# A change to a kernel

A Trainium2 kernel in raw Bass. Each change is traced through the code before it is run; then its result is given, and at the end why.

## The inputs

From the reference program:

~~~python
kernel_name = 'mk_seq_postln_d1_jaxref_r2_d9e247'
~~~

The reference program's inputs, by name, type and shape:

~~~text
L0_attn_x: float32 [4, 2048, 512]
L0_attn_time_maa_x: float32 [1, 1, 512]
L0_attn_time_maa_w: float32 [1, 1, 512]
L0_attn_time_maa_k: float32 [1, 1, 512]
L0_attn_time_maa_v: float32 [1, 1, 512]
L0_attn_time_maa_r: float32 [1, 1, 512]
L0_attn_time_maa_g: float32 [1, 1, 512]
L0_attn_maa_w1: float32 [512, 160]
L0_attn_maa_w2: float32 [5, 32, 512]
L0_attn_time_decay: float32 [1, 1, 512]
L0_attn_td_w1: float32 [512, 64]
L0_attn_td_w2: float32 [64, 512]
L0_attn_u: float32 [16, 32]
L0_attn_Wr: float32 [512, 512]
L0_attn_Wk: float32 [512, 512]
L0_attn_Wv: float32 [512, 512]
L0_attn_Wg: float32 [512, 512]
L0_attn_Wo: float32 [512, 512]
L0_attn_ln_g: float32 [512]
L0_attn_ln_b: float32 [512]
L0_ffn_W_fc: float32 [2048, 512]
L0_ffn_ln_w: float32 [2048]
L0_ffn_ln_b: float32 [2048]
L0_ffn_W_proj: float32 [512, 2048]
~~~

## The kernel

This version passes the check below. Parts that the changes do not touch are left out, as marked.

~~~python
from contextlib import ExitStack
import numpy as np
import concourse.bass as bass
from concourse import mybir
F32 = mybir.dt.float32
F16 = mybir.dt.float16
F32R = mybir.dt.float32r
U32 = mybir.dt.uint32
ALU = mybir.AluOpType
ACT = mybir.ActivationFunctionType
AX = mybir.AxisListType
B, T, C = 4, 2048, 512
HEADS, HD = 16, 32
HID = 2048
MIXR, DECR = 32, 64
CH = 64
COLS = B * CH
KC = C // 128
HPG = 128 // HD
MH = HID // 128
TILES = T // CH
PAIRS = B // 2
BLK = 32
# ... lines 24 to 26 left out
LEVELS = (2, 4, 8, 16)
# ... lines 28 to 30 left out
W_R, W_K, W_V, W_G, W_O = range(5)
# ... lines 32 to 34 left out
M_SEQ = ([(f"{m}{g}", "dve") for m in ("mk", "mv", "mr", "mg") for g in range(2)]
         + [("w1a", "tanh"), ("w1b", "tanh"), ("mw0", "dve"), ("mw1", "dve")])
# ... lines 37 to 43 left out
class Ring:
    def __init__(self, seq, depth, filled, emptied, before={}, banks=None):
# ... lines 46 to 48 left out
        self.before = before
        self.banks = banks or [i % depth for i in range(self.n)]
        assert self.n % depth == 0
    def bank(self, name):
        return self.banks[self.names.index(name)]
    def full(self, it, name):
        return it * self.n + self.names.index(name) + 1 + self.before.get("filled", 0)
    def read(self, it, name):
        i = self.names.index(name)
        return it * self.by.count(self.by[i]) + self.by[:i + 1].count(self.by[i]) + self.before.get(self.by[i], 0)
    def wait_free(self, eng, it, name, first):
# ... lines 60 to 63 left out
        before = self.names[i % self.n]
        eng.wait_ge(self.emptied[self.by[i % self.n]], self.read(it if i >= 0 else it - 1, before))
# ... lines 66 to 71 left out
def rwkv_ffn_kernel(nc, x_ch, x_tok, w_all, w1, w2a, w2b, td1, td2, par, wfc, wpj, ffn_wb, c_f32, c_mask, out,
                    tiles=TILES):
    with ExitStack() as ctx:
        def sb(name, shape, dt=F32):
            return ctx.enter_context(nc.sbuf_tensor(name, shape, dt))
        def sem(name):
            return ctx.enter_context(nc.semaphore(name))
        WALL = sb("WALL", [128, 5, KC, C])
        W1 = sb("W1", [128, KC, 5 * MIXR])
# ... lines 81 to 85 left out
        WPJ = sb("WPJ", [128, MH, C], F16)
# ... lines 87 to 92 left out
        IDENT = CF[:, o:o + 128]; o += 128
        BLKMASK = CF[:, o:o + 128]; o += 128
        ONES = CF[:, o:o + 128]; o += 128
        HEAD_MEAN = CF[:, o:o + HPG]; o += HPG
# ... lines 97 to 107 left out
        TMA, TMH = K1[:, 0:COLS], K1[:, COLS:2 * COLS]
        TMB, TMBH = K1[0:MIXR, 2 * COLS:3 * COLS], K1[0:MIXR, 3 * COLS:4 * COLS]
        KT = ARENA1[:, 7168:8192].rearrange("p (q n) -> p q n", q=PAIRS)
        S = ARENA2[:, 0:512].rearrange("p (c b n) -> p c b n", b=B, c=KC)
        XF = [ARENA2[:, 512 + 1024 * i:1536 + 1024 * i] for i in range(2)]
        YSB, YSQ = XF
        KM = ARENA2[:, 2560:3584]
        RM = ARENA2[:, 3584:4608]
        XTOK = KM.rearrange("p (h c) -> p h c", h=PAIRS)
        D = ARENA2[:, 4608:5632]
        G = ARENA2[:, 5632:6656]
        XT = sb("XT", [128, KC * B, CH + 1])
        XX = sb("XX", [128, KC * B, CH])
        MTALL = sb("MT", [128, 5, COLS], F32R)
        MT = [MTALL[:, f, :] for f in range(5)]
        TZ = sb("TZ", [128, 128])[:, :]
        TOT = {1: D}
        for n in (2, 4, 8, 16, 32, 64):
            TOT[n] = sb(f"TOT{n}", [128, KC * COLS // n])[:, :]
        V = sb("V", [128, PAIRS, C])
# ... lines 128 to 138 left out
        GR = sb("GR", [128, 2, 128])
# ... lines 140 to 155 left out
        psP = ctx.enter_context(nc.psum_tensor("psP", [128, 2, 512], F32))
        psW = ctx.enter_context(nc.psum_tensor("psW", [128, 2, 512], F32))
        psX = ctx.enter_context(nc.psum_tensor("psX", [128, 512], F32))
        psY = ctx.enter_context(nc.psum_tensor("psY", [128, 512], F32))
        psF = ctx.enter_context(nc.psum_tensor("psF", [128, 2, 512], F32))
# ... lines 161 to 167 left out
        m_full, m_dve = sem("m_full"), sem("m_read_dve")
        w_full, w_act, w_dve = sem("w_full"), sem("w_read_act"), sem("w_read_dve")
        x_full, x_act, x_dve = sem("x_full"), sem("x_read_act"), sem("x_read_dve")
        tm_first, tm_ready, down_step = sem("tm_first"), sem("tm_ready"), sem("down_step")
# ... lines 172 to 175 left out
        tm_rounded, mt_high, mt_low, w2_split = sem("tm_rounded"), sem("mt_high"), sem("mt_low"), sem("w2_split")
        gate_tanh, d_ready = sem("gate_tanh"), sem("d_ready")
        k1_even, k1_odd = sem("k1_even"), sem("k1_odd")
        rb_act, rb_dve = sem("rb_act"), sem("rb_dve")
        r_scaled, k_scaled, tot_ready = sem("r_scaled"), sem("k_scaled"), sem("tot_ready")
# ... lines 181 to 189 left out
        P = Ring(P_SEQ, 2, p_full, {"act": p_act, "dve": p_dve})
        M = Ring(M_SEQ, 2, m_full, {"dve": m_dve, "tanh": tm_ready}, {"filled": 2, "dve": 2, "tanh": 2})
        M_BANKS = (psX, psY)
        W = Ring(W_SEQ, 2, w_full, {"act": w_act, "dve": w_dve})
        X = Ring(X_SEQ, 1, x_full, {"act": x_act, "dve": x_dve})
        F = Ring(F_SEQ, 2, f_full, {"act": f_act, "stats": f_stats, "product": f_product}, banks=F_BANKS)
        xprev, xcur = XT[:, :, 0:CH], XT[:, :, 1:CH + 1]
        def cc(buf, c):
            return buf[:, c * COLS:(c + 1) * COLS]
        def halves(buf, n):
            v = buf.rearrange("p (q two n) -> p q two n", two=2, n=n)
# ... lines 201 to 203 left out
        def rows(h):
            return slice(HD * h, HD * (h + 1))
        def level_queries(i, n, h):
            return (RB[i % 2][rows(h), :, h, :].rearrange("p c (q n) -> p c q n", n=n),
                    halves(RM[rows(h), :], n)[1].rearrange("p (c q) n -> p c q n", c=KC))
        NPL = len(LEVELS) + 2
# ... lines 210 to 220 left out
        def _(sp):
            for dst, src in ((CF[:, :], c_f32), (CM[:, :], c_mask), (PAR[:, :, :], par), (FWB[:, :, :], ffn_wb)):
                sp.dma_start(dst, src).then_inc(const_in, 16)
# ... lines 224 to 229 left out
            for dst, src in ((W1[:, :, :], w1), (TD1[:, :, :], td1),
                             (TD2[0:DECR, :], td2), (TD2[DECR:2 * DECR, :], td2), (WALL[:, W_K, :, :], w_all[:, W_K, :, :])):
                sp.dma_start(dst, src).then_inc(weights_in, 16)
            for f in range(5):
                for copy in range(4):
                    sp.dma_start(W2RAW[f // 2][rows(copy), f % 2, :], w2a[rows(f), :] if f < 4 else w2b).then_inc(weights_in, 16)
            for w in (W_R, W_G, W_O):
                sp.dma_start(WALL[:, w, :, :], w_all[:, w, :, :]).then_inc(weights_in, 16)
            def tile(it, first, ffn):
# ... lines 239 to 243 left out
                sp.wait_ge(x_full, X.full(it, "kt1"))
# ... lines 245 to 263 left out
        def _(pe):
# ... lines 265 to 268 left out
            pe.matmul(psP[:, 1, 0:1], ONES, SC[:, 9:10], start=True, stop=True).then_inc(su_pe, 1)
            pe.wait_ge(su_dve, 3)
            pe.transpose(psX[0:2, 0:128], SC[:, 10:12], IDENT).then_inc(su_pe, 1)
            pe.wait_ge(su_dve, 4)
            pe.matmul(psY[:, 0:1], ONES[0:2, :], SC[0:2, 14:15], start=True, stop=True)
            pe.matmul(psY[:, 1:2], ONES[0:2, :], SC[0:2, 15:16], start=True, stop=True).then_inc(su_pe, 1)
            def against_second(v):
                for m in range(MH):
                    for part, h in enumerate((VHI, VLO)):
                        mm = pe.matmul(psW[:, v, :], h[:, v, m:m + 1].broadcast_to([128, 128]), WPJ[:, m, :],
                                       start=(m == 0 and part == 0), stop=(m == MH - 1 and part == 1))
                mm.then_inc(su_pe, 1)
            pe.wait_ge(su_dve, 5)
            pe.wait_ge(quantised, 8)
# ... lines 283 to 295 stand in the diff
                pe.wait_ge(mt_low, 10 * (t + 1) + 2 * f + 2)
                lhs, rhs = W2S[:, f, :], MT[f]
                for g in range(2):
                    wait_free(f"{name}{g}")
                    for c in range(2):
                        mm = pe.matmul(M_BANKS[M.bank(f"{name}{g}")][:, COLS * c:COLS * (c + 1)],
# ... lines 302 to 307 stand in the diff
                    M.wait_free(pe, it, name, first)
                def channels(name, w, f, slot, groups=(0, 1)):
                    pe.wait_ge(xf_ready, 5 * it + f + 1)
                    for g in groups:
                        P.wait_free(pe, it, f"{name}{g}", first)
                        for c in range(2):
                            for k in range(KC):
                                mm = pe.matmul(psP[:, P.bank(f"{name}{g}"), COLS * c:COLS * (c + 1)],
                                               WALL[:, w, k, 128 * (2 * g + c):128 * (2 * g + c + 1)], cc(XF[slot], k),
                                               start=(k == 0), stop=(k == KC - 1))
                        mm.then_inc(p_full, 1)
                mix(it - 1, 1, "mk", wait_free)
                pe.wait_ge(xf_ready, 5 * it + 1)
                P.wait_free(pe, it, "td1", first)
                for k in range(KC):
                    for h in range(2):
                        mm = pe.matmul(psP[DECR * h:DECR * (h + 1), P.bank("td1"), 0:128], TD1[:, k, :], cc(XF[1], k)[:, 128 * h:128 * (h + 1)],
                                       start=(k == 0), stop=(k == KC - 1), skip_group_check=True)
                mm.then_inc(p_full, 1)
# ... lines 327 to 329 left out
                pe.wait_ge(p_act, P.read(it, "td1"))
                for h in range(2):
                    P.wait_free(pe, it, f"td2{h}", first)
                for c in range(KC):
                    for h in range(2):
                        r = slice(DECR * h, DECR * (h + 1))
                        mm = pe.matmul(psP[:, P.bank(f"td2{h}"), 128 * c:128 * (c + 1)], TD2[r, 128 * c:128 * (c + 1)], TZ[r, :],
                                       start=True, stop=True)
                        if c == KC - 1:
                            mm.then_inc(p_full, 1)
# ... lines 340 to 346 left out
                for p in range(PAIRS):
                    P.wait_free(pe, it, f"v{p}", first)
                    for k in range(KC):
                        mm = pe.matmul(psP[:, P.bank(f"v{p}"), :], cc(XF[1], k)[:, 128 * p:128 * (p + 1)],
                                       WALL[:, W_V, k, :], start=(k == 0), stop=(k == KC - 1))
                    mm.then_inc(p_full, 1)
# ... lines 353 to 361 left out
                for p in range(PAIRS):
# ... lines 363 to 366 left out
                    for c in range(KC):
                        for q in range(4):
                            o = 128 * p + BLK * q
                            mm = pe.matmul(psW[BLK * q:BLK * (q + 1), W.bank(name), 128 * c:128 * (c + 1)],
                                           cc(K1, c)[:, o:o + BLK], RB[p][:, c, :, BLK * q:BLK * (q + 1)],
                                           start=True, stop=True, skip_group_check=True)
                    mm.then_inc(w_full, 1)
# ... lines 374 to 376 left out
                for i, n in enumerate(LEVELS):
                    name = f"l{n}"
                    W.wait_free(pe, it, name, first)
                    pe.wait_ge(k_scaled, NPL * it + i + 1)
                    pe.wait_ge(rb_act, 7 * it + i + 3)
                    pe.wait_ge(rb_dve, 7 * it + i + 3)
                    for c in range(KC):
                        for q in range(8):
                            o = 256 * (q // 4) + 64 * c
                            mm = pe.matmul(psW[BLK * (q % 4):BLK * (q % 4 + 1), W.bank(name), o:o + 64],
                                           cc(KM, c)[:, BLK * q:BLK * (q + 1)],
                                           RB[RB_SEQ[name]][:, c, :, 16 * q:16 * (q + 1)],
                                           start=True, stop=True, skip_group_check=True)
                    mm.then_inc(w_full, 1)
                    if ffn:
                        ffn.down(0, i)
                pe.wait_ge(k_scaled, NPL * it + 5)
                pe.wait_ge(rb_act, 7 * it + 7)
                pe.wait_ge(rb_dve, 7 * it + 7)
                for p in range(PAIRS):
                    name = f"l32_{p}"
                    W.wait_free(pe, it, name, first)
                    for c in range(KC):
                        for h in range(2):
                            b = 2 * p + h
                            mm = pe.matmul(psW[64 * h:64 * h + BLK, W.bank(name), 128 * c:128 * (c + 1)],
                                           cc(KM, c)[:, CH * b:CH * b + BLK], RB[0][:, c, :, BLK * b:BLK * (b + 1)],
                                           start=True, stop=True, skip_group_check=True)
                    mm.then_inc(w_full, 1)
                if ffn:
                    ffn.stats(0)
                def keys(p):
                    X.wait_free(pe, it, f"kt{p}", first)
                    for c in range(KC):
                        mm = pe.transpose(psX[:, 128 * c:128 * (c + 1)], cc(KM, c)[:, 128 * p:128 * (p + 1)], IDENT)
                    mm.then_inc(x_full, 1)
                def from_state(p):
# ... lines 414 to 416 left out
                    elif not first:
                        pe.wait_ge(x_dve, X.read(it - 1, "kv1"))
                    for c in range(KC):
                        for h in range(2):
                            b = 2 * p + h
                            for g in range(HPG):
                                pe.matmul(psY[rows(g), 128 * c + CH * h:128 * c + CH * (h + 1)], S[rows(g), c, b, :],
                                          cc(RM, c)[rows(g), CH * b:CH * (b + 1)], start=(c == 0 and h == 0), stop=False,
                                          skip_group_check=True)
                def from_chunk(p):
# ... lines 427 to 429 left out
                    pe.wait_ge(w_act, W.read(it, f"l32_{p}"))
                    for c in range(KC):
                        for h in range(HPG):
                            mm = pe.matmul(psY[rows(h), 128 * c:128 * (c + 1)], V[:, p, 128 * c + HD * h:128 * c + HD * (h + 1)],
                                           AB[:, HPG * c + h, :], start=False, stop=True, skip_group_check=True)
                    mm.then_inc(y_full, 1)
                pe.wait_ge(m_dve, M.read(it, "mg1"))
                pe.wait_ge(k_scaled, NPL * it + 6)
                keys(0)
                pe.wait_ge(su_pool, 2)
                pe.wait_ge(r_scaled, NPL * it + 6)
                pe.wait_ge(p_act, P.read(it, "v1"))
# ... lines 442 to 450 left out
                def values(p):
                    for c in range(KC):
                        for h in range(2):
                            r = slice(CH * h, CH * (h + 1))
                            o = BLK * (PAIRS * c + p)
                            for g in range(HPG):
                                n = slice(128 * c + HD * g, 128 * c + HD * (g + 1))
                                mm = pe.matmul((psX, psY)[h][rows(g), o:o + HD], KT[r, p, n], V[r, p, n],
                                               start=True, stop=True, skip_group_check=True)
                            if p == PAIRS - 1 and c == KC - 1:
                                mm.then_inc(x_full, 1)
                pe.wait_ge(su_pool, 2)
                pe.wait_ge(x_act, X.read(it, "kt1"))
# ... lines 464 to 470 left out
                for p in range(PAIRS):
                    for c in range(KC):
                        o = HEADS * p + HPG * c
                        mm = pe.matmul(psP[:, P.bank("var"), o:o + HPG], cc(YSQ, c)[:, 128 * p:128 * (p + 1)], HEAD_MEAN,
                                       start=True, stop=True, skip_group_check=True)
                mm.then_inc(p_full, 1)
                if ffn:
                    ffn.up(1, 3)
                    ffn.down(1, 0)
                    ffn.down(1, 1)
                    ffn.down(1, 2)
                pe.wait_ge(rs_inv, 2 * it + 2)
                for g in range(2):
                    P.wait_free(pe, it, f"rb{g}", first)
                    for c in range(2):
                        for p in range(PAIRS):
                            mm = pe.transpose(psP[:, P.bank(f"rb{g}"), COLS * c + 128 * p:COLS * c + 128 * (p + 1)],
                                              RSX[:, p, 128 * (2 * g + c):128 * (2 * g + c + 1)], IDENT)
# ... lines 489 to 497 stand in the diff
                    for k in range(KC):
                        mm = pe.matmul(psP[:, P.bank(f"wo{p}"), :], cc(YSB, k)[:, 128 * p:128 * (p + 1)], WALL[:, W_O, k, :],
                                       start=(k == 0), stop=(k == KC - 1))
                    mm.then_inc(p_full, 1)
                    if p == 0:
                        mix(it, 0, "mw", wait_free)
                if ffn:
                    ffn.stats(1)
            def feed_forward(j, before):
                first = before is None
                def tokens():
                    for p in range(PAIRS):
                        pe.wait_ge(x1_ready, 2 * j + p + 1)
                        W.wait_free(pe, j, f"xt{p}", first)
                        for c in range(KC):
                            mm = pe.transpose(psW[:, W.bank(f"xt{p}"), 128 * c:128 * (c + 1)], X1[:, p, 128 * c:128 * (c + 1)], IDENT)
                        mm.then_inc(w_full, 1)
                def up(p, g):
                    if g == 0:
                        pe.wait_ge(w_dve, W.read(j, f"xt{p}"))
                    name = f"fc{g}_{p}"
                    F.wait_free(pe, j, name, first)
                    for m in range(4):
                        for k in range(KC):
                            for part, x in enumerate((XHI, XLO)):
                                mm = pe.matmul(psF[:, F.bank(name), 128 * m:128 * (m + 1)],
                                               WFC[:, k, 128 * (4 * g + m):128 * (4 * g + m + 1)], x[:, p, k, :],
                                               start=(k == 0 and part == 0), stop=(k == KC - 1 and part == 1))
                    mm.then_inc(f_full, 1)
                def stats(p):
                    pe.wait_ge(sums_folded, 2 * (PAIRS * j + p) + 2)
                    F.wait_free(pe, j, f"st_{p}", first)
                    for i in range(2):
                        mm = pe.matmul(psF[:, F.bank(f"st_{p}"), i:i + 1], GR[:, i, :], ONES[:, 0:1], start=True, stop=True)
                    mm.then_inc(f_full, 1)
                def down(j, p, part):
# ... lines 534 to 536 left out
                    for m in range(MH // 4 * part, MH // 4 * (part + 1)):
                        for h in (HHI, HLO):
                            mm = pe.matmul(psF[:, F.bank(f"pj_{p}"), :], h[:, m, :], WPJ[:, m, :],
                                           start=(m == 0 and h is HHI), stop=(m == MH - 1 and h is HLO))
                    mm.then_inc(f_full if part == 3 else down_step, 1)
                def alone():
                    late()
                    tokens()
                    for p in range(PAIRS):
                        for g in range(4):
                            up(p, g)
                        for part in range(4):
                            down(j, p, part)
                        stats(p)
                def late():
                    if not first:
                        down(before, 1, 3)
                return FeedForward(tokens=tokens, up=up, stats=stats, down=lambda p, part: down(j, p, part), late=late, alone=alone)
            over_tiles(pe, tile, feed_forward)
        @block.scalar
# ... lines 557 to 577 stand in the diff
                if not first:
                    act.wait_ge(tot_ready, NPL * it)
                    act.wait_ge(r_scaled, NPL * it)
                    act.wait_ge(k_scaled, NPL * it)
                for g in range(2):
                    act.wait_ge(p_full, P.full(it, f"td2{g}"))
                    for k in range(KC):
                        e = act.activation(cc(D, k)[:, 128 * g:128 * (g + 1)], psP[:, P.bank(f"td2{g}"), 128 * k:128 * (k + 1)], ACT.Exp,
                                           bias=PAR[:, k, DECAY:DECAY + 1])
                    e.then_inc(p_act, 1)
                act.wait_ge(p_act, P.read(it, "td21"))
                act.activation(D, D, ACT.Exp, scale=-1.0).then_inc(d_ready, 1)
                if ffn:
                    ffn.tokens()
                if not first:
                    act.wait_ge(x_full, X.full(it - 1, "kv1"))
                    act.wait_ge(p_dve, P.read(it - 1, "wo1"))
                act.wait_ge(mt_low, 10 * (it + 1))
                for g in range(2):
                    act.wait_ge(p_full, P.full(it, f"k{g}"))
                    src = psP[:, P.bank(f"k{g}"), :]
                    copy(halves(K1[:, 512 * g:512 * (g + 1)], 1)[0], halves(src, 1)[0]).then_inc(k1_even, 1)
                    copy(KM[:, 512 * g:512 * (g + 1)], src).then_inc(p_act, 1)
                for p in range(PAIRS):
                    act.wait_ge(p_full, P.full(it, f"v{p}"))
                    if ffn and p == 0:
                        ffn.up(0, 0)
                    copy(V[:, p, :], psP[:, P.bank(f"v{p}"), :]).then_inc(p_act, 1)
                for g in range(2):
                    act.wait_ge(p_full, P.full(it, f"r{g}"))
                    if ffn and g == 0:
                        ffn.up(0, 1)
                    copy(RM[:, 512 * g:512 * (g + 1)], psP[:, P.bank(f"r{g}"), :]).then_inc(p_act, 1)
                act.wait_ge(p_act, P.read(it, "r1"))
                for p in range(PAIRS):
                    if not first:
                        act.wait_ge(w_full, W.full(it - 1, "l32_1" if p == 0 else "l16"))
                    for h in range(HPG):
                        e = copy(RB[p][rows(h), :, h, 1:128:2],
                                 RM[rows(h), :].rearrange("p (c t) -> p c t", c=KC)[:, :, 128 * p + 1:128 * (p + 1):2])
# ... lines 618 to 620 left out
                def gate(g):
                    act.wait_ge(p_full, P.full(it, f"g{g}"))
                    act.activation(G[:, 512 * g:512 * (g + 1)], psP[:, P.bank(f"g{g}"), :], ACT.Tanh, scale=0.5).then_inc(gate_tanh, 1)
# ... lines 624 to 626 left out
                for i, n in enumerate(LEVELS + (BLK,)):
                    act.wait_ge(r_scaled, NPL * it + i + 1)
                    act.wait_ge(w_full, W.full(it, W_SEQ[i][0]))
                    for h in range(HPG - 1):
                        dst, src = level_queries(i, n, h)
                        e = copy(dst, src)
# ... lines 633 to 637 left out
                def matrices(p):
                    if not first or p:
                        act.wait_ge(y_full, 2 * it + p)
                    if p == 0:
                        act.wait_ge(w_dve, W.read(it, "l16"))
                    for q in range(3 if p else 4):
                        r = slice(BLK * q, BLK * (q + 1))
                        e = copy(AB[r, :, BLK * q:BLK * (q + 1)],
                                 A[r, 512 * p:512 * (p + 1)].rearrange("p (h t) -> p h t", h=HEADS))
                    e.then_inc(ab_diag, 1)
                    act.wait_ge(w_full, W.full(it, f"l32_{p}"))
                    for h in range(2):
                        r = slice(64 * h, 64 * h + BLK)
                        e = copy(AB[r, :, 64 * h + BLK:64 * h + 2 * BLK],
                                 psW[r, W.bank(f"l32_{p}"), :].rearrange("p (h t) -> p h t", h=HEADS))
# ... lines 653 to 658 left out
                for q in range(PAIRS):
                    act.wait_ge(x_full, X.full(it, f"kt{q}"))
                    copy(KT[:, q, :], psX[:, :]).then_inc(x_act, 1)
                matrices(1)
                squares(0)
                if ffn:
                    ffn.up(1, 0)
                squares(1)
                if ffn:
                    for g in range(1, 4):
                        ffn.up(1, g)
                act.wait_ge(p_full, P.full(it, "var"))
                act.activation(RS[:, :, :, :], psP[:, P.bank("var"), 0:PAIRS * HEADS].rearrange("p (q c h) -> p q c h", q=PAIRS, c=KC),
                               ACT.Sqrt, bias=EPS[:, 0:1]).then_inc(p_act, 1)
# ... lines 673 to 681 stand in the diff
                    for p in range(PAIRS):
                        act.wait_ge(w_full, W.full(j, f"xt{p}"))
                        copy(XHI[:, p, :, :], psW[:, W.bank(f"xt{p}"), :].rearrange("p (c t) -> p c t", c=KC)).then_inc(xhi_ready, 1)
                def up(p, g):
                    u = 4 * p + g
                    act.wait_ge(f_full, F.full(j, f"fc{g}_{p}"))
                    if u >= 2 or not first:
                        act.wait_ge(hlo_ready, 8 * j + u - 1)
                        act.wait_ge(sums_added, 3 * (PAIRS * j + p) + (-1, 0, 1, 1)[g])
                    act.activation(GG[:, u % 2, 0, :], psF[:, F.bank(f"fc{g}_{p}"), :], ACT.Gelu).then_inc(f_act, 1)
                    act.wait_ge(f_act, 8 * j + u + 1)
                    if p or not first:
                        if g == 3:
                            act.wait_ge(f_full, F.full(j if p else j - 1, f"pj_{1 - p}"))
                        else:
                            act.wait_ge(down_step, 6 * j + 3 * p - 2 + g)
                    for m in range(4):
                        k = 4 * g + m
                        e = act.activation(HHI[:, k, :], GG[:, u % 2, 0, 128 * m:128 * (m + 1)], ACT.Copy, scale=FWB[:, 0, k:k + 1])
# ... lines 701 to 710 left out
        def _(pool):
# ... lines 712 to 717 left out
                pool.tensor_scalar(BELOW[1], RAW[k], SC[:, 20 + i:21 + i], None,
                                   ALU.is_lt).then_inc(below_ready, 1)
            pool.wait_ge(quantised, 4)
            pool.memset(ARENA1[:, 0:6144], 0.0).then_inc(su_pool, 1)
            pool.wait_ge(quantised, 8)
            pool.memset(ARENA2[:, 0:512], 0.0).then_inc(su_pool, 1)
            pool.wait_ge(su_dve, 6)
            pool.wait_ge(su_pool, 2)
            pool.wait_ge(weights_in, 16 * NWEIGHTS)
            for i in range(3):
                if i:
                    pool.wait_ge(w2_split, 2 * i)
                w = W2S[:, 2 * i:min(2 * i + 2, 5), :]
                pool.tensor_copy(w, W2RAW[i]).then_inc(w2_split, 1)
# ... lines 732 to 741 stand in the diff
                pool.wait_ge(mt_low, 10 * (t + 1) + 10)
            pool.wait_ge(w2_split, 6)
            mix_low(-1)
            def inverse_root(v):
                return pool.tensor_tensor(v, v, MINUS_HALF.broadcast_to([128, v.shape[1]]), ALU.pow)
            def tile(it, first, ffn):
                pool.wait_ge(xt_in, 16 * (it + 1))
                for f, name in ((1, "mk1"), (2, "mv1"), (3, "mr1"), (4, "mg1")):
                    pool.wait_ge(m_dve, M.read(it, name))
                    v = XF[(f + 1) % 2].rearrange("p (q t) -> p q t", t=CH)
                    pool.tensor_tensor(v, v, xcur, ALU.add).then_inc(xf_ready, 1)
                    if f == 1 and ffn:
                        ffn.late()
                    if f == 3:
                        pool.wait_ge(p_act, P.read(it, "k1"))
                        pool.tensor_tensor(halves(K1, 1)[1].rearrange("p (c q) n -> p c (q n)", c=KC),
                                           halves(KM, 1)[1].rearrange("p (c q) n -> p c (q n)", c=KC),
                                           PAR[:, :, U:U + 1].broadcast_to([128, KC, COLS // 2]), ALU.mult).then_inc(k1_odd, 1)
# ... lines 760 to 768 left out
                pool.wait_ge(w_dve, W.read(it, "l16"))
                r = slice(BLK * 3, BLK * 4)
                pool.tensor_tensor(AB[r, :, BLK * 3:BLK * 4], A[r, 512:1024].rearrange("p (h t) -> p h t", h=HEADS),
                                   ONES[r, 0:BLK].unsqueeze(1).broadcast_to([BLK, HEADS, BLK]), ALU.mult).then_inc(ab_rest, 1)
                pool.wait_ge(ab_rest, it + 1)
                pool.wait_ge(tot_ready, NPL * it + 6)
                pool.wait_ge(y_full, 2 * it + 2)
                if not first:
                    pool.wait_ge(x_dve, X.read(it - 1, "kv1"))
                state = S.rearrange("p c b n -> p (c b) n")
                pool.tensor_tensor(state, state, grow(TOT[64], HD), ALU.mult).then_inc(s_decayed, 1)
                if ffn:
                    ffn.normed()
                pool.wait_ge(p_dve, P.read(it, "g0"))
                pool.wait_ge(y_affine, KC * it + 2)
                pool.tensor_tensor(YSB[:, 0:512], YSB[:, 0:512], G[:, 0:512], ALU.mult).then_inc(z_ready, 1)
# ... lines 785 to 821 left out
        def _(dve):
# ... lines 823 to 836 left out
            dve.tensor_reduce(SC[0:2, 12:13], psX[0:2, 0:128], AX.X, ALU.max).then_inc(setup_step, 1)
            dve.wait_ge(setup_step, 3)
            dve.tensor_scalar(SC[0:2, 14:16], IDENT[0:2, 0:2], SC[0:2, 12:13], None, ALU.mult).then_inc(su_dve, 1)
            dve.wait_ge(su_pe, 4)
            dve.tensor_scalar(AMAX, psY[:, 0:2], 1e-30, None, ALU.max).then_inc(setup_step, 1)
# ... lines 842 to 844 left out
            dve.tensor_scalar(FWB[:, 0, :], FWB[:, 0, :], SC[:, 2:3], None, ALU.mult)
            dve.tensor_scalar(FWB[:, 1, :], FWB[:, 1, :], SC[:, 3:4], None, ALU.mult).then_inc(setup_step, 1)
            for i in range(2):
                dve.wait_ge(su_pe, i + 1)
                dve.tensor_scalar(SC[:, 16 + i:17 + i], psP[:, i, 0:1], 1.0 / (C * HID), GAMMA_EPS, ALU.mult, ALU.add).then_inc(setup_step, 1)
            dve.wait_ge(setup_step, 8)
            dve.tensor_scalar(SC[:, 18:20], SC[:, 16:18], 0.5, None, ALU.mult)
            dve.tensor_scalar(SC[:, 20:22], SC[:, 16:18], -0.5, None, ALU.mult).then_inc(setup_step, 1)
# ... lines 853 to 877 left out
            dve.tensor_scalar(VMEAN, VMEAN, 1.0 / HD, None, ALU.mult).then_inc(setup_step, 1)
# ... lines 879 to 881 left out
            dve.tensor_scalar(PAR[:, :, LN_G:LN_B + 1], PAR[:, :, LN_G:LN_B + 1], 0.5, None, ALU.mult).then_inc(su_dve, 1)
# ... lines 883 to 887 left out
            def mixed_by_x(it):
                dve.wait_ge(xx_ready, it + 1)
                for k in range(KC):
                    q = slice(B * k, B * (k + 1))
                    e = dve.scalar_tensor_tensor(out=cc(XF[1], k).rearrange("p (q t) -> p q t", t=CH), in0=XX[:, q, :],
                                                 scalar=PAR[:, k, MAA_X:MAA_X + 1], in1=xcur[:, q, :], op0=ALU.mult, op1=ALU.add)
                e.then_inc(xm_ready, 1)
            def mix(t, f, name, before):
                if before:
                    dve.wait_ge(p_full, P.full(t, before))
                for g in range(2):
                    dve.wait_ge(m_full, M.full(t, f"{name}{g}"))
                    for c in range(2):
                        k = 2 * g + c
                        e = dve.scalar_tensor_tensor(
                            out=cc(XF[(f + 1) % 2], k), in0=M_BANKS[M.bank(f"{name}{g}")][:, COLS * c:COLS * (c + 1)],
                            scalar=PAR[:, k, MIX_PAR[f]:MIX_PAR[f] + 1],
                            in1=XX[:, B * k:B * (k + 1), :].rearrange("p q t -> p (q t)"), op0=ALU.add, op1=ALU.mult)
                    e.then_inc(m_dve, 1)
            def decay_input(t):
                mix(t, 0, "mw", None)
                dve.wait_ge(m_dve, M.read(t, "mw1"))
                v = XF[1].rearrange("p (q t) -> p q t", t=CH)
# ... lines 911 to 915 left out
            dve.tensor_scalar(BSUM[:, :], psW[:, 1, :], AMAX[:, 1:2], None, ALU.mult).then_inc(su_dve, 1)
            decay_input(-1)
            def tile(it, first, ffn):
                dve.wait_ge(tm_ready, M.read(it - 1, "w1b"))
# ... lines 920 to 923 left out
                mix(it, 2, "mv", "td1")
                if ffn:
                    ffn.late()
                    ffn.tokens()
                mix(it, 3, "mr", "k1")
                if ffn:
                    ffn.late_normed()
                    ffn.up(0, 0)
                    ffn.late_stored()
                mix(it, 4, "mg", "v1")
                if ffn:
                    ffn.up(0, 1)
                def queries(i, n):
                    dve.wait_ge(r_scaled, NPL * it + i + 1)
# ... lines 938 to 966 stand in the diff
                        dve.wait_ge(w_full, W.full(it - 1, "l32_1" if p == 0 else "l16"))
                    for h in range(HPG):
                        e = dve.tensor_tensor(RB[p][rows(h), :, h, 0:128:2],
# ... lines 970 to 977 stand in the diff
                    dve.wait_ge(ab_diag, 2 * it)
                    dve.wait_ge(ab_rest, it)
                for p in range(PAIRS):
                    dve.wait_ge(w_full, W.full(it, f"l1_{p}"))
                    dve.tensor_tensor(A[:, 512 * p:512 * (p + 1)].rearrange("p (h t) -> p h t", t=BLK),
                                      psW[:, W.bank(f"l1_{p}"), :].rearrange("p (h t) -> p h t", t=BLK),
                                      MASK1.unsqueeze(1).broadcast_to([128, HEADS, BLK]), ALU.mult).then_inc(w_dve, 1)
                dve.wait_ge(w_dve, W.read(it, "l1_1"))
# ... lines 986 to 997 stand in the diff
                    mask = CM[:, 16 * i:16 * (i + 1)].rearrange("p (q n) -> p q n", n=n).unsqueeze(1).broadcast_to([128, 2 * HEADS, nq, n])
# ... lines 999 to 1007 stand in the diff
                if ffn:
                    ffn.finish()
                for g in range(2):
                    dve.wait_ge(gate_tanh, 2 * it + g + 1)
                    dve.scalar_tensor_tensor(out=G[:, 512 * g:512 * (g + 1)], in0=G[:, 512 * g:512 * (g + 1)], scalar=1.0,
                                             in1=psP[:, P.bank(f"g{g}"), :], op0=ALU.add, op1=ALU.mult).then_inc(p_dve, 1)
                def outputs(p):
                    dve.wait_ge(y_full, 2 * it + p + 1)
                    dve.tensor_copy(YSB.rearrange("p (c t) -> p c t", c=KC)[:, :, 128 * p:128 * (p + 1)],
                                    psY[:, :].rearrange("p (c t) -> p c t", c=KC)).then_inc(y_copied, 1)
                def state(h):
                    dve.wait_ge(x_full, X.full(it, f"kv{h}"))
                    dve.wait_ge(s_decayed, it + 1)
                    s = S.rearrange("p c (q two) n -> p (c q) two n", two=2)[:, :, h, :]
                    dve.tensor_tensor(s, s, (psX, psY)[h][:, 0:KC * PAIRS * HD].rearrange("p (k n) -> p k n", n=HD), ALU.add).then_inc(x_dve, 1)
                outputs(0)
                dve.wait_ge(m_dve, M.read(it, "mg1"))
# ... lines 1025 to 1036 left out
                dve.wait_ge(p_full, P.full(it, "var"))
                mixed_by_x(it + 1)
                dve.wait_ge(p_act, P.read(it, "var"))
# ... lines 1040 to 1046 left out
                for g in range(2):
                    dve.wait_ge(p_full, P.full(it, f"rb{g}"))
                    v = YSB[:, 512 * g:512 * (g + 1)]
                    dve.tensor_tensor(v, v, psP[:, P.bank(f"rb{g}"), :], ALU.mult).then_inc(p_dve, 1)
                    dve.wait_ge(p_dve, P.read(it, f"rb{g}"))
                    for k in (2 * g, 2 * g + 1):
                        dve.tensor_scalar(cc(YSB, k), cc(YSB, k), PAR[:, k, LN_G:LN_G + 1], PAR[:, k, LN_B:LN_B + 1],
                                          ALU.mult, ALU.add).then_inc(y_affine, 1)
                dve.wait_ge(y_affine, KC * it + 4)
                dve.wait_ge(p_dve, P.read(it, "g1"))
                dve.tensor_tensor(YSB[:, 512:1024], YSB[:, 512:1024], G[:, 512:1024], ALU.mult).then_inc(z_ready, 1)
# ... lines 1058 to 1065 left out
                for p in range(PAIRS):
                    dve.wait_ge(p_full, P.full(it, f"wo{p}"))
                    dve.tensor_tensor(X1[:, p, :], psP[:, P.bank(f"wo{p}"), :], XTOK[:, p, :], ALU.add).then_inc(p_dve, 1)
                    dve.wait_ge(p_dve, P.read(it, f"wo{p}"))
# ... lines 1070 to 1078 left out
            def feed_forward(j, before):
                first = before is None
                def normalise():
                    dve.wait_ge(rstd_ready, j + 1)
                    for p in range(PAIRS):
                        dve.tensor_scalar(X1[:, p, :], X1[:, p, :], MV[:, p, 0:1], RSTD[:, p:p + 1],
                                          ALU.subtract, ALU.mult).then_inc(x1_ready, 1)
                def tokens():
                    for p in range(PAIRS):
                        dve.wait_ge(xhi_ready, 2 * j + p + 1)
                        dve.tensor_tensor(XLO[:, p, :, :], psW[:, W.bank(f"xt{p}"), :].rearrange("p (c t) -> p c t", c=KC),
# ... lines 1090 to 1101 left out
                def up(p, g):
                    u = 4 * p + g
                    dve.wait_ge(hhi_ready, 8 * j + u + 1)
                    for m in range(4):
                        k = 4 * g + m
                        e = dve.scalar_tensor_tensor(out=HLO[:, k, :], in0=GG[:, u % 2, 0, 128 * m:128 * (m + 1)], scalar=FWB[:, 0, k:k + 1],
                                                     in1=HHI[:, k, :], op0=ALU.mult, op1=ALU.subtract)
# ... lines 1109 to 1117 left out
                def moments(j, p):
                    st, s = ST[:, p, :], 4 * (PAIRS * j + p)
                    dve.wait_ge(f_full, F.full(j, f"st_{p}"))
                    dve.tensor_scalar(st[:, 0:2], psF[:, F.bank(f"st_{p}"), 0:2], 1.0 / HID, None, ALU.mult).then_inc(f_stats, 1)
                    dve.wait_ge(f_stats, F.read(j, f"st_{p}"))
                    dve.tensor_scalar(st[:, 2:3], st[:, 0:1], -1.0, None, ALU.mult).then_inc(st_step, 1)
                    dve.wait_ge(st_step, s + 1)
                    dve.tensor_scalar(st[:, 3:4], st[:, 0:1], st[:, 2:3], st[:, 1:2], ALU.mult, ALU.add).then_inc(st_step, 1)
                    dve.wait_ge(st_step, s + 2)
                    dve.tensor_scalar(FV[:, p:p + 1], st[:, 3:4], 0.0, LN_EPS, ALU.max, ALU.add).then_inc(st_step, 1)
                def product(j, p):
                    st, s = ST[:, p, :], 4 * (PAIRS * j + p)
                    dve.wait_ge(f_full, F.full(j, f"pj_{p}"))
                    pj = psF[:, F.bank(f"pj_{p}"), :]
                    dve.scalar_tensor_tensor(out=pj, in0=WSUM[:, :], scalar=st[:, 2:3], in1=pj, op0=ALU.mult, op1=ALU.add)
                    dve.wait_ge(root_taken, 2 * (PAIRS * j + p) + 1)
                    dve.tensor_scalar(FSC[:, p:p + 1], FV[:, p:p + 1], AMAX[:, 0:1], None, ALU.mult).then_inc(st_step, 1)
                    dve.wait_ge(st_step, s + 4)
                    dve.wait_ge(x1_biased, PAIRS * j + p + 1)
                    dve.scalar_tensor_tensor(out=OUT[:, p, :], in0=pj, scalar=FSC[:, p:p + 1], in1=OUT[:, p, :],
                                             op0=ALU.mult, op1=ALU.add).then_inc(f_product, 1)
                def normed(j, p):
                    dve.wait_ge(f_product, F.read(j, f"pj_{p}"))
# ... lines 1141 to 1146 left out
                def stored(j, p):
                    dve.wait_ge(root_taken, 2 * (PAIRS * j + p) + 2)
                    dve.tensor_scalar(OUT[:, p, :], OUT[:, p, :], FMV[:, p, 0:1], OSD[:, p:p + 1],
                                      ALU.subtract, ALU.mult).then_inc(out_ready, 1)
# ... lines 1151 to 1188 left out
def kernel(**inputs):
# ... lines 1190 to 1196 left out
    cuts = np.stack([padded[:, i * CH:i * CH + CH + 1] for i in range(TILES)])
    cuts = np.concatenate([cuts, np.zeros_like(cuts[:1])])
    x_ch = cuts.reshape(TILES + 1, B, CH + 1, KC, 128).transpose(0, 4, 3, 1, 2).reshape(TILES + 1, 128, KC * B, CH + 1)
    x_tok = x.reshape(PAIRS, 2, TILES, CH, C).transpose(2, 1, 3, 0, 4).reshape(TILES, 128, PAIRS, C)
# ... lines 1201 to 1220 left out
    return np.ascontiguousarray(out.reshape(TILES, 2, CH, PAIRS, C).transpose(3, 1, 0, 2, 4).reshape(B, T, C))
~~~

## The check

Each version is built for the chip and then run in the instruction-level simulator with its race detector on. The run must end, and the outputs must be finite and agree with the reference within bounds. A version can fail by a data race, a semaphore race, a deadlock, NaN or inf, wrong values, a read of memory that it has not written, or a refusal by the build. The simulator fills memory that was never written with NaN and refuses most reads of bytes that still belong to an earlier tile.

## Change 1, to the kernel above

~~~diff
--- before.py
+++ after.py
@@ -283,13 +283,20 @@
             against_second(0)
             pe.wait_ge(weights_in, 16 * NWEIGHTS)
             pe.wait_ge(su_pool, 1)
-            def tanh_argument(ps, lo, n):
+            def tanh_argument(name):
+                ps = M_BANKS[M.bank(name)]
                 for k in range(KC):
-                    mm = pe.matmul(ps, W1[:, k, lo:lo + n], cc(XF[1], k), start=(k == 0), stop=(k == KC - 1))
+                    if name == "w1a":
+                        mm = pe.matmul(ps[:, 0:COLS], W1[:, k, 0:4 * MIXR], cc(XF[1], k), start=(k == 0), stop=(k == KC - 1))
+                    else:
+                        for q in range(4):
+                            mm = pe.matmul(ps[MIXR * q:MIXR * (q + 1), 0:CH], W1[:, k, 4 * MIXR:5 * MIXR],
+                                           cc(XF[1], k)[:, CH * q:CH * (q + 1)], start=(k == 0), stop=(k == KC - 1),
+                                           skip_group_check=True)
                 return mm
             pe.wait_ge(xm_ready, 1)
-            tanh_argument(psX[:, 0:COLS], 0, 4 * MIXR).then_inc(tm_first, 1)
-            tanh_argument(psY[0:MIXR, 0:COLS], 4 * MIXR, MIXR).then_inc(tm_first, 1)
+            tanh_argument("w1a").then_inc(tm_first, 1)
+            tanh_argument("w1b").then_inc(tm_first, 1)
             against_second(1)
             def mix(t, f, name, wait_free):
                 pe.wait_ge(mt_high, 5 * (t + 1) + f + 1)
@@ -302,6 +309,7 @@
                                        lhs[:, 128 * (2 * g + c):128 * (2 * g + c + 1)], rhs, start=True, stop=True)
                     mm.then_inc(m_full, 1)
             pe.wait_ge(w2_split, 6)
+            pe.wait_ge(tm_ready, 2)
             mix(-1, 0, "mw", lambda name: None)
             def tile(it, first, ffn):
                 def wait_free(name):
@@ -489,9 +497,9 @@
                     mm.then_inc(p_full, 1)
                 pe.wait_ge(xm_ready, it + 2)
                 pe.wait_ge(x_dve, X.read(it, "kv1"))
-                for name, lo, n in (("w1a", 0, 4 * MIXR), ("w1b", 4 * MIXR, MIXR)):
+                for name in ("w1a", "w1b"):
                     wait_free(name)
-                    tanh_argument(M_BANKS[M.bank(name)][0:n, 0:COLS], lo, n).then_inc(m_full, 1)
+                    tanh_argument(name).then_inc(m_full, 1)
                 pe.wait_ge(z_ready, 2 * it + 2)
                 for p in range(PAIRS):
                     P.wait_free(pe, it, f"wo{p}", first)
@@ -557,21 +565,29 @@
         def _(act):
             def copy(o, i):
                 return act.activation(o, i, ACT.Copy)
-            def mix_high(t):
+            def high(t, f):
+                src = TMA[rows(f), :] if f < 4 else TMB
+                copy(MT[f][rows(0), :], src)
+                copy(MT[f][rows(2), :], src).then_inc(mt_high, 1)
+            def mix_high(t, arguments, n):
+                act.wait_ge(tm_ready, M.read(t, "w1a"))
+                copy(TMH.bitcast(F32R), TMA[:, :]).then_inc(tm_rounded, 1)
+                high(t, 0)
+                act.wait_ge(arguments, n)
+                ps = M_BANKS[M.bank("w1b")]
+                for q in range(4):
+                    e = act.activation(TMB[:, CH * q:CH * (q + 1)], ps[MIXR * q:MIXR * (q + 1), 0:CH], ACT.Tanh)
+                e.then_inc(tm_ready, 1)
+                for f in range(1, 4):
+                    high(t, f)
                 act.wait_ge(tm_ready, M.read(t, "w1b"))
-                copy(TMH.bitcast(F32R), TMA[:, :]).then_inc(tm_rounded, 1)
                 copy(TMBH.bitcast(F32R), TMB[:, :]).then_inc(tm_rounded, 1)
-                for f in range(5):
-                    src = TMA[rows(f), :] if f < 4 else TMB
-                    copy(MT[f][rows(0), :], src)
-                    copy(MT[f][rows(2), :], src).then_inc(mt_high, 1)
+                high(t, 4)
             act.wait_ge(su_dve, 6)
             act.wait_ge(su_pool, 2)
             act.wait_ge(tm_first, 1)
             act.activation(TMA[:, :], psX[:, 0:COLS], ACT.Tanh).then_inc(tm_ready, 1)
-            act.wait_ge(tm_first, 2)
-            act.activation(TMB[:, :], psY[0:MIXR, 0:COLS], ACT.Tanh).then_inc(tm_ready, 1)
-            mix_high(-1)
+            mix_high(-1, tm_first, 2)
             def tile(it, first, ffn):
                 act.wait_ge(p_full, P.full(it, "td1"))
                 act.activation(TZ[:, :], psP[:, P.bank("td1"), 0:128], ACT.Tanh).then_inc(p_act, 1)
@@ -673,9 +689,7 @@
                 act.wait_ge(m_full, M.full(it, "w1a"))
                 act.wait_ge(mt_low, 10 * (it + 1))
                 act.activation(TMA[:, :], M_BANKS[M.bank("w1a")][:, 0:COLS], ACT.Tanh).then_inc(tm_ready, 1)
-                act.wait_ge(m_full, M.full(it, "w1b"))
-                act.activation(TMB[:, :], M_BANKS[M.bank("w1b")][0:MIXR, 0:COLS], ACT.Tanh).then_inc(tm_ready, 1)
-                mix_high(it)
+                mix_high(it, m_full, M.full(it, "w1b"))
             def feed_forward(j, before):
                 first = before is None
                 def tokens():
@@ -732,10 +746,12 @@
                 pool.wait_ge(w2_split, 2 * i + 1)
                 pool.tensor_tensor(w[64:128, :, :], W2RAW[i][64:128, :, :], w[64:128, :, :].bitcast(F32), ALU.subtract).then_inc(w2_split, 1)
             def mix_low(t):
-                pool.wait_ge(tm_rounded, 2 * t + 4)
+                pool.wait_ge(tm_rounded, 2 * t + 3)
                 for n in range(10):
                     if n:
                         pool.wait_ge(mt_low, 10 * (t + 1) + n)
+                    if n == 8:
+                        pool.wait_ge(tm_rounded, 2 * t + 4)
                     f = n // 2
                     whole, high = (TMA[rows(f), :], TMH[rows(f), :]) if f < 4 else (TMB, TMBH)
                     pool.tensor_tensor(MT[f][rows(1 + 2 * (n % 2)), :], whole, high, ALU.subtract).then_inc(mt_low, 1)
@@ -938,29 +954,31 @@
                     dve.wait_ge(w_full, W.full(it, W_SEQ[i][0]))
                     dst, src = level_queries(i, n, HPG - 1)
                     dve.tensor_copy(dst, src).then_inc(rb_dve, 1)
-                def scale(i, n):
-                    scale_right(i, n)
-                    scale_left(i, n)
+                def totals():
+                    for i in range(NPL):
+                        t = TOT[2 ** i].rearrange("p (q two) -> p two q", two=2)
+                        if i:
+                            dve.wait_ge(tot_ready, NPL * it + i)
+                        dve.tensor_tensor(TOT[2 ** (i + 1)], t[:, 0, :], t[:, 1, :], ALU.mult).then_inc(tot_ready, 1)
                 def scale_right(i, n):
                     tl = TOT[n].rearrange("p (q two) -> p two q", two=2)[:, 0, :]
                     right = halves(RM, n)[1]
                     dve.wait_ge(rb_act, 7 * it + i + 2)
                     dve.wait_ge(rb_dve, 7 * it + i + 2)
+                    if i:
+                        dve.wait_ge(r_scaled, NPL * it + i)
                     dve.tensor_tensor(right, right, grow(tl, n), ALU.mult).then_inc(r_scaled, 1)
-                    if 0 < i < NPL - 1:
-                        queries(i, 2 * n)
                 def scale_left(i, n):
-                    tl, tr = TOT[n].rearrange("p (q two) -> p two q", two=2)[:, 0, :], TOT[n].rearrange("p (q two) -> p two q", two=2)[:, 1, :]
+                    tr = TOT[n].rearrange("p (q two) -> p two q", two=2)[:, 1, :]
                     if i == 0:
                         dve.wait_ge(k1_odd, it + 1)
                     else:
                         dve.wait_ge(w_full, W.full(it, f"l{n}" if n < 32 else "l32_1"))
+                        dve.wait_ge(k_scaled, NPL * it + i)
                     left = halves(KM, n)[0]
                     dve.tensor_tensor(left, left, grow(tr, n), ALU.mult).then_inc(k_scaled, 1)
-                    dve.tensor_tensor(TOT[2 * n], tl, tr, ALU.mult).then_inc(tot_ready, 1)
-                    dve.wait_ge(tot_ready, NPL * it + i + 1)
-                    dve.wait_ge(r_scaled, NPL * it + i + 1)
-                    dve.wait_ge(k_scaled, NPL * it + i + 1)
+                dve.wait_ge(d_ready, it + 1)
+                totals()
                 dve.wait_ge(p_act, P.read(it, "r1"))
                 for p in range(PAIRS):
                     if not first:
@@ -970,8 +988,9 @@
                                                RM[rows(h), :].rearrange("p (c t) -> p c t", c=KC)[:, :, 128 * p:128 * (p + 1):2],
                                                PAR[rows(h), :, U:U + 1].broadcast_to([HD, KC, 64]), ALU.mult)
                     e.then_inc(rb_dve, 1)
-                dve.wait_ge(d_ready, it + 1)
-                scale(0, 1)
+                dve.wait_ge(tot_ready, NPL * it + 6)
+                scale_right(0, 1)
+                scale_left(0, 1)
                 queries(0, 2)
                 if not first:
                     dve.wait_ge(p_dve, P.read(it - 1, "rb1"))
@@ -986,12 +1005,14 @@
                 if ffn:
                     ffn.up(0, 2)
                 scale_right(1, 2)
+                queries(1, 4)
                 if ffn:
                     ffn.up(0, 3)
                 for i, n in enumerate(LEVELS):
-                    if i:
-                        scale_right(i + 1, n)
+                    scale_right(i + 2, 2 * n)
                     scale_left(i + 1, n)
+                    if i + 2 < NPL - 1:
+                        queries(i + 2, 4 * n)
                     av = A.rearrange("p (h q two n) -> p h q two n", two=2, n=n, h=2 * HEADS)[:, :, :, 1, :]
                     nq = 16 // n
                     data = psW[:, W.bank(f"l{n}"), :].rearrange("p (h q n) -> p h q n", h=2 * HEADS, n=n)
@@ -999,9 +1020,8 @@
                     after_wait(i)
                     dve.copy_predicated(av, mask, data).then_inc(w_dve, 1)
                     dve.wait_ge(w_dve, W.read(it, f"l{n}"))
-                    if ffn and n == 2:
+                    if ffn and n == 4:
                         ffn.fold(0, 0)
-                scale_right(5, 32)
                 if ffn:
                     ffn.fold(0, 1)
                 scale_left(5, 32)
~~~

### Trace

1. The hunks, in order.
 - PE `tanh_argument(name)`: "w1a" fills `psX[:, 0:256]` as before. "w1b" becomes four column tiles, `psY[32q:32q+32, 0:64]`, from `XF[1]` columns 64q.
 - PE gains `wait_ge(tm_ready, 2)` before `mix(-1, 0, "mw")`.
 - The PE tile loop calls it by name.
 - ACT `mix_high` is split: TMH, then `high(t, 0)`, then the w1b tanh in four pieces into TMB, then `high` 1 to 3, TMBH and `high` 4. Semaphores: `tm_ready`, `tm_rounded`, `mt_high`.
 - Pool `mix_low` waits `tm_rounded` 2t+3, then 2t+4 at n=8.
 - DVE: `totals()` makes TOT[2..64] up front; `scale_right` runs one level earlier; `queries` calls move; `fold(0, 0)` moves from n=2 to n=4.

2. w1b shapes. Lhs `W1[:, k, 128:160]` has K=128, M=32; rhs is [128, 64]; the output is 32 partitions by 64 columns at start partition 0, 32, 64 or 96. Do the four `start=(k == 0)` matmuls damage each other, with q as the inner loop? The Trainium skill's PSUM page puts the zero region at the bank times the quadrants written. Each q owns one quadrant, so its k=0 clear touches only its own sums. k=1..3 then add, and `skip_group_check=True` covers interleaved groups. All four use the full row range, so no two row tiles meet in the bank.

3. Bank choice: M_SEQ has w1a at index 8, w1b at 9, mw0 at 10, mw1 at 11, depth 2. So w1a and mw0 use psX, w1b and mw1 use psY. `M_BANKS` and `M` exist before the blocks. ACT reads `ps[32q:32q+32, 0:64]` and writes `TMB[:, 64q:64q+64]`, [32, 64] both. q=0..3 fills 0..255, so all of TMB is written. Partition-shifted ACT operands at quadrant starts match `copy(MT[f][rows(0), :], TMA[rows(f), :])`.

4. Who may overwrite psY while ACT still reads w1b? At setup, mt_high 1 now arrives before the w1b tanh, so it no longer protects psY. The added `pe.wait_ge(tm_ready, 2)` does. In a tile, mw1's `wait_free` waits on the reader of index 9: `M.read(it, "w1b")` = 2it+2+2. Counts: setup gives tm_ready 1 (TMA) and 2 (TMB); tile 0 gives 3 and 4; tile 5 gives 13 and 14. `M.read(0, "w1b")` = 4 and `M.read(5, "w1b")` = 14 agree. mw0 writes psX after w1a's read, value 2it+3.

5. Setup hang? PE issues both w1 groups (tm_first 1, 2) and `against_second(1)` before waiting for tm_ready 2. ACT needs tm_first 2 only. No cycle. In a tile, ACT waits `M.full(it, "w1b")`, which PE raises before its mt_high wait.

6. ACT order and TMA/TMB/MT. `mix_high` begins with `wait_ge(tm_ready, M.read(t, "w1a"))`: value 1 at t=-1, 3 at t=0. It covers every TMA read. TMB is read by `TMBH` and `high(t, 4)` after waiting for `M.read(t, "w1b")`. The increment sits on the fourth tanh; the TensorE and PSUM pages call the ScalarE queue strict FIFO, and the preceding three run on that queue. Overwriting TMB and TMBH needs Pool's old reads done: `wait_ge(mt_low, 10 * (it + 1))` stands before the tile's TMA write, therefore before these too. K1 under TMB was read by l1 matmuls, which precede PE's w1a.

7. Pool: tm_rounded before tile t is 2(t+1)=2t+2; TMH makes 2t+3, TMBH 2t+4. For t=-1 the waits are 1 and 2. n=0..7 reads TMA/TMH, and n=8, 9 read TMB/TMBH after the second wait. MT rows 1 and 3 might still be under matmul from mg of the previous mix; tm_rounded 2t+3 follows `M.full(it, "w1a")`, and w1a comes after those matmuls on PE. PE needs mt_low +2 for f=0 (n=0, 1), whose rows 0 and 2 come with mt_high +1. MT is complete there.

8. `totals()`: i=0..5 with NPL=6. Widths are D 1024, then 512, 256, 128, 64, 32, 16. Each i>0 waits `tot_ready` 6it+i; the total is 6, and `wait_ge(tot_ready, 6it+6)` precedes the scales. D is ready by `d_ready`. ACT raises it before its k, v and r copies, so moving this wait ahead of `P.read(it, "r1")` adds no cycle. Is TOT[64] still being read by Pool for tile it-1? DVE's `state(h)` waits `s_decayed` it+1 of its own tile, before the next `totals()`. ACT rewrites D only after `r_scaled` and `k_scaled` reach 6it, covering both level-0 readers.

9. Scale and query order. rb counts per tile: 2 initial, then queries 0..4, seven in all.
 - Before the loop: right 0, left 0, queries 0, l1 masks, right 1 (waits rb 3), queries 1 (w_full l1_1).
 - Trip 0: right 2 waits rb 4, meaning queries 1. ACT can deliver it from r_scaled 2 and l1_1. Left 1 waits l2, which needs k_scaled 1, rb 3 and the l1_0 mask. Queries 2 waits r_scaled 3 and l2.
 - Trip 1: right 3 waits rb 5; left 2 waits l4, which needs k_scaled 2, rb 4 and the l1_1 mask. Queries 3 follows.
 - Trip 2: right 4 waits rb 6, left 3 waits l8, queries 4 waits r_scaled 5 and l8.
 - Trip 3: right 5 waits rb 7, left 4 waits l16, with no queries since 5<5 is false.
 - After it: left 5 waits l32_1, which needs k_scaled 5, rb 7 and the l16 combine.
 Level queries are still taken after the preceding right scale and before the next one.

10. The removed triple wait. TOT is covered by `totals`; RM read-after-write by `wait_ge(r_scaled, 6it+i)` and the query's own wait; KM by `wait_ge(k_scaled, 6it+i)`. Each was raised once per level, so i means level i-1 is complete. Level 0 needs neither: rb waits and `p_act` cover it. PE's reads of KM at level n finish before left n by `w_full`. RM scaled early is read by PE only in `from_state`, after r_scaled +6.

11. `fold(0, 0)` later: its body and the Pool side are left out. Printed PE code needs `sums_folded` only in `ffn.stats(0)`, after l32_1. The l4 matmuls and l4 combine show no wait on folding. ACT's `up(1, 0)` waits `sums_added`, but it stands after `matrices(1)`, so no printed cycle results. The hidden lines cannot be checked further.

12. Weighing: no fault is met on any printed line. The riskiest new access is ACT's w1b read of psY after mt_high has released PE; `pe.wait_ge(tm_ready, 2)` closes it at setup and mw1's `wait_free` in the tiles. The remaining doubt lies in unseen fold and Pool lines. The version is forecast to pass.

Verdict before the run: it passes the check (chance of passing: 87 in 100).

### Result

The version passed the check.

## Why change 1 passed

A near version failed with a data race:

~~~text
PsumBankConflict: PSUM bank conflict (core 0): PE WRITE(psY) and the earlier Activation READ(psY) both use PSUM bank 5, partitions 0-31, and nothing orders them: the earlier instruction is Activation instruction #11 and engine PE is only synchronized with Activation instructions through #4.
Prior Instruction I-3255 : ACT Activation wait:S[tm_first]>=2 out=[dt.float32@ARENA1_set+7680:[[8192, 32], [1, 64]]] in=[dt.float32@psY_set:[[512, 32], [1, 64]], 0, 1, 0] func=ActivationFunctionType.Tanh 
[cut]
~~~

From that version to this one:

~~~diff
--- before.py
+++ after.py
@@ -310,4 +310,5 @@
                     mm.then_inc(m_full, 1)
             pe.wait_ge(w2_split, 6)
+            pe.wait_ge(tm_ready, 2)
             mix(-1, 0, "mw", lambda name: None)
             def tile(it, first, ffn):
@@ -569,14 +570,15 @@
                 copy(MT[f][rows(0), :], src)
                 copy(MT[f][rows(2), :], src).then_inc(mt_high, 1)
-            def mix_high(t):
+            def mix_high(t, arguments, n):
                 act.wait_ge(tm_ready, M.read(t, "w1a"))
                 copy(TMH.bitcast(F32R), TMA[:, :]).then_inc(tm_rounded, 1)
-                for f in range(4):
-                    high(t, f)
-            def last_tanh(t):
+                high(t, 0)
+                act.wait_ge(arguments, n)
                 ps = M_BANKS[M.bank("w1b")]
                 for q in range(4):
                     e = act.activation(TMB[:, CH * q:CH * (q + 1)], ps[MIXR * q:MIXR * (q + 1), 0:CH], ACT.Tanh)
                 e.then_inc(tm_ready, 1)
+                for f in range(1, 4):
+                    high(t, f)
                 act.wait_ge(tm_ready, M.read(t, "w1b"))
                 copy(TMBH.bitcast(F32R), TMB[:, :]).then_inc(tm_rounded, 1)
@@ -586,7 +588,5 @@
             act.wait_ge(tm_first, 1)
             act.activation(TMA[:, :], psX[:, 0:COLS], ACT.Tanh).then_inc(tm_ready, 1)
-            mix_high(-1)
-            act.wait_ge(tm_first, 2)
-            last_tanh(-1)
+            mix_high(-1, tm_first, 2)
             def tile(it, first, ffn):
                 act.wait_ge(p_full, P.full(it, "td1"))
@@ -690,7 +690,5 @@
                 act.wait_ge(mt_low, 10 * (it + 1))
                 act.activation(TMA[:, :], M_BANKS[M.bank("w1a")][:, 0:COLS], ACT.Tanh).then_inc(tm_ready, 1)
-                mix_high(it)
-                act.wait_ge(m_full, M.full(it, "w1b"))
-                last_tanh(it)
+                mix_high(it, m_full, M.full(it, "w1b"))
             def feed_forward(j, before):
                 first = before is None
~~~

The easiest place to break is setup. PE's `mix(-1, 0, "mw", lambda name: None)` has no ring wait, and mw1 writes psY, where w1b's argument sits until the tanh reads it. Before change 1 `mix_high` waited for w1b's `tm_ready` ahead of any `mt_high`, so `mt_high` protected psY. Now `high(t, 0)` comes first.

The near version shows the gap. Counting its ACT instructions: TMA tanh 1, TMH 2, `high(t, 0)` 3 and 4, `high` 1 to 3 5 to 10, first w1b tanh 11. The message names #11, reading psY partitions 0-31, and PE synchronized only through #4, which is `mt_high` 1. The message's PE write is mw1's matmul: it is PE's first write to psY after w1b's argument, and the next one, mk1, would have waited for `mt_high` 2.

In the passing order the w1b tanhs are 5 to 8, still after #4, so moving them alone would not order them. `pe.wait_ge(tm_ready, 2)` does, since the second increment sits on the fourth tanh. In tiles `M.wait_free` gives mw1 the wait for `M.read(it, "w1b")`, 2it+4.

The rule, from the message and the Trainium skill's PSUM page: two engines on one bank and 32-partition quadrant must be ordered.

The trace in hindsight. Step 4 decided it, naming the exact psY hazard and its closing line.

Step 5: "ACT needs tm_first 2 only" is false. ACT also waits for `su_dve` 6, `su_pool` 2 and `tm_first` 1. There is still no cycle with the new wait, because both w1 groups (`tm_first` 1 and 2) are issued before it, and `su_dve` 6 and `su_pool` 2 need nothing that PE issues after it.

Step 11: "only in `ffn.stats(0)`" is false. The `sums_folded` wait stands in `stats(p)`, which is also called as `ffn.stats(1)`, later in the tile.

The recounted semaphore values in steps 4, 6, 7 and 9 agree with the code. Step 9 assumes the left-out W_SEQ order, and step 11 rests on the left-out fold body and Pool lines. The pass settles both doubts for the simulator; a chip run is not run.

To carry over. When a change raises a semaphore before a PSUM read that it used to follow, check every later writer of that bank, above all a setup call that passes an empty `wait_free`, for a wait that still covers that read.
